# A change to a kernel

A Trainium2 kernel in raw Bass. Each change is traced through the code before it is run; then its result is given, and at the end why.

## The inputs

From the reference program:

~~~python
kernel_name = 'mk_decoder_preln_d1_seqx_r8_5c9738'
~~~

The reference program's inputs, by name, type and shape:

~~~text
x: float32 [4, 512, 128]
ctx_1024: float32 [4, 77, 128]
L0_attn_Wu: float32 [256, 128]
L0_attn_bu: float32 [256]
L0_attn_Wv: float32 [256, 128]
L0_attn_bv: float32 [256]
L0_attn_Wo: float32 [128, 256]
L0_attn_bo: float32 [128]
L0_attn_zero: float32 [8, 1]
L0_attn_pos: float32 [8, 255]
L0_xattn_Wq: float32 [128, 16, 64]
L0_xattn_Wk: float32 [128, 16, 64]
L0_xattn_Wv: float32 [128, 16, 64]
L0_xattn_Wo: float32 [16, 64, 128]
L0_xattn_proj: float32 [128, 64]
L0_ffn_router_w: float32 [8, 128]
L0_ffn_w_gate: float32 [8, 256, 128]
L0_ffn_w_up: float32 [8, 256, 128]
L0_ffn_w_down: float32 [8, 128, 256]
~~~

## The kernel

This version passes the check below. Parts that the changes do not touch are left out, as marked.

~~~python
import concourse.bass as bass
from concourse import mybir
from contextlib import ExitStack
F32 = mybir.dt.float32
F32R = mybir.dt.float32r
BF16 = mybir.dt.bfloat16
I32 = mybir.dt.int32
U32 = mybir.dt.uint32
ALU = mybir.AluOpType
ACT = mybir.ActivationFunctionType
AX = mybir.AxisListType
P = 128
NB = 4
POS = 512
TPB = POS // P
TILES = NB * TPB
D1 = 256
MH, MHD = 8, 32
CTX = 77
H, DH, M = 16, 64, 128
HA = P + 2
G = 4
NG = H // G
UNITS = H // 2
LAG = 3
E, HID = 8, 256
TOKENS = NB * POS
TOPK = 2
CAP = TOKENS
ROW = P + 2
PAD_ROW = E * CAP
BLOCKS = 40
RING = 8
EARLY = 2 * RING
LATE = BLOCKS - EARLY
EBITS = 3
LN_EPS = 1e-5
RMS_EPS = 1e-8
RELU_EPS = 1e-3
RATIO = float(M) ** -0.5
NO_DEST = TOPK * TOKENS
def decoder_kernel(nc, x, ctxT, wuv, bu, bv, woaT, bo, coef, wkv, wqo, projT, router, wgu, wd,
                   out, xs, ys):
    with ExitStack() as ctx:
        def sb(name, shape, dt=F32, stack=ctx):
            return stack.enter_context(nc.sbuf_tensor(name, shape, dt))
        def sem(name):
            return ctx.enter_context(nc.semaphore(name))
        X = sb("X", [P, TILES, P])
# ... lines 50 to 68 left out
        before = sb("before", [P, P], BF16)
# ... lines 70 to 78 left out
            def sa(name, shape, dt=F32):
                return sb(name, shape, dt, first)
# ... lines 81 to 105 left out
            xnT_lo = sa("xnT_lo", [P, POS], F32R)
            v_hist = sa("v_hist", [P, NB, 2, POS])
            u_sb = sa("u_sb", [P, 2, POS])
            ln1 = sa("ln1", [P, 9, TILES])
            p_half = sa("p_half", [P, TILES])
            p_mone = sa("p_mone", [P, TILES])
        V_EPS, RSTD, STD, RMS, INV, SCALE, ONE_RSTD, NEG_SHIFT, SHIFT = range(9)
        wgu_hi = sb("wgu_hi", [P, E, 2 * HID], F32R)
        wgu_lo = sb("wgu_lo", [P, E, 2 * HID], F32R)
        wd_hi = sb("wd_hi", [P, E, HID], F32R)
        wd_lo = sb("wd_lo", [P, E, HID], F32R)
        rows = sb("rows", [P, TOPK, TPB, ROW])
        y3T = sb("y3T", [P, POS])
        l_sub = sb("l_sub", [P, TPB, E])
        l_exp = sb("l_exp", [P, TPB, E])
        l_sum = sb("l_sum", [P, TPB])
        prob = sb("prob", [P, TPB, E])
        top_v = sb("top_v", [P, TPB, 8])
        top_i = sb("top_i", [P, TPB, 8], U32)
        top_f = sb("top_f", [P, TPB, TOPK])
# ... lines 126 to 144 left out
        with ExitStack() as second:
            def sc(name, shape, dt=F32):
                return sb(name, shape, dt, second)
            relu_z = sc("relu_z", [P, 2, POS])
            q = sc("q", [P, 2, POS])
            q_hi = sc("q_hi", [P, 4, POS], F32R)
            q_lo = sc("q_lo", [P, 4, POS], F32R)
            rden = sc("rden", [P, 2, TPB])
            wgu_raw = sc("wgu_raw", [P, 2, 2 * HID])
            wd_raw = sc("wd_raw", [P, 2, HID])
        xb = sb("xb", [P, RING, ROW])
        meta = sb("meta", [P, RING, 2], I32)
        xT_hi = sb("xT_hi", [P, 2, P], F32R)
        xT_lo = sb("xT_lo", [P, 2, P], F32R)
        silu_g = sb("silu_g", [P, 2, HID])
        hid = sb("hid", [P, 2, HID])
        hT_hi = sb("hT_hi", [P, 2, HID], F32R)
        hT_lo = sb("hT_lo", [P, 2, HID], F32R)
        yo = sb("yo", [P, RING, P])
        y_back = sb("y_back", [P, TOPK, NB, POS])
        bank = [ctx.enter_context(nc.psum_tensor(f"bank{i}", [P, POS], F32)) for i in range(2)]
        num = ctx.enter_context(nc.psum_tensor("num", [P, TPB, POS], F32))
        bank += [num[:, i, :] for i in range(4)]
        bank += [ctx.enter_context(nc.psum_tensor(f"bank{i}", [P, POS], F32)) for i in (6, 7)]
        bank = [b if i in (2, 3, 4, 5) else b[:, :] for i, b in enumerate(bank)]
        uv_bank, kv_bank, ks_bank, o_bank, t_bank = bank[0:2], bank[2:4], bank[4:6], bank[6], bank[7]
        fold_bank = uv_bank + ks_bank
        z_bank = bank[0:2]
        ld_x = [sem(f"ld_x{n}") for n in range(NB)]
        ld_proj, ld_wqo, ld_ctx, ld_wuv = map(sem, ("ld_proj", "ld_wqo", "ld_ctx", "ld_wuv"))
        ld_wkv = [sem(f"ld_wkv{g}") for g in range(NG)]
        ld_small, ld_woa = map(sem, ("ld_small", "ld_woa"))
        ld_moe = [sem("ld_moe_even"), sem("ld_moe_odd")]
        filled = sem("filled")
        waits_passed = sem("waits_passed")
        consts = sem("consts")
        stats_done = sem("stats_done")
        moments_done = sem("moments_done")
        ln1_step = sem("ln1_step")
        ctx_hi_done, ctx_lo_done = sem("ctx_hi_done"), sem("ctx_lo_done")
        wuv_hi_done, wuv_lo_done = sem("wuv_hi_done"), sem("wuv_lo_done")
# ... lines 186 to 203 left out
            sem, ("ln3_stats", "ln3_moments", "ln3_step", "y3_done", "y3T_done", "y3_twice"))
        logits_full, exp_done, rank_full = sem("logits_full"), sem("exp_done"), sem("rank_full")
        route = sem("route")
        dest_done, sent = sem("dest_done"), sem("sent")
        moe_hi_done, moe_split = sem("moe_hi_done"), sem("moe_split")
        table_step = sem("table_step")
        ld_xb = [sem(f"ld_xb{j}") for j in range(RING)]
        meta_done, tx_full, xT_hi_done, xT_lo_done = map(sem, ("meta_done", "tx_full", "xT_hi_done", "xT_lo_done"))
        gu_full, silu_done, hid_done = sem("gu_full"), sem("silu_done"), sem("hid_done")
        th_full, hT_hi_done, hT_lo_done = sem("th_full"), sem("hT_hi_done"), sem("hT_lo_done")
        dn_full, yo_done = sem("dn_full"), sem("yo_done")
        y_sent = [sem(f"y_sent{j}") for j in range(RING)]
        ld_y = [sem(f"ld_y{n}") for n in range(NB)]
        add_step = sem("add_step")
        stored = sem("stored")
        block = ctx.enter_context(nc.Block())
        def t_job(kind, n):
            order = [("xn", 0)]
            for m in range(1, NB):
                order += [("xn", m), ("out", m - 1), ("y2", m - 1)]
            order += [("out", NB - 1), ("y2", NB - 1)]
            return order.index((kind, n))
        def split_matmul(ps, a_hi, a_lo, b_hi, b_lo, start=True, stop=True):
            nc.tensor.matmul(ps, a_hi, b_hi, start=start, stop=False)
            nc.tensor.matmul(ps, a_hi, b_lo, start=False, stop=False)
            return nc.tensor.matmul(ps, a_lo, b_hi, start=False, stop=stop)
        def batch(t, n):
            return t[:, n, :] if isinstance(n, int) else t[:, bass.ds(n, 1), :].rearrange("p a c -> p (a c)")
        def tile_of(n, t):
            return X[:, TPB * n + t, :] if isinstance(n, int) else \
                X[:, bass.ds(n * TPB + t, 1), :].rearrange("p a c -> p (a c)")
# ... lines 235 to 238 left out
        FILL_ROWS = xs_blocks.shape[1]
        CONSTS = 16 + RING
        PE_MIXER, PE_OUT, PE_Y2, ACT_Y2, DVE_Y2, POOL_LN2 = 1, 2, 6, 6, 3, 2
        SPLIT = (3, 4, 6, 7, 9, 10, 12, 13)
        DVE_SPLIT = tuple(k - 2 for k in SPLIT)
        POOL_NORM = 3
        SCATTER = (13, 13, 14, 15)
        LATE_LO = (13, 14, 15)
        EARLY_LO = H - len(LATE_LO)
        DVE_NORM = 1
        DVE_ROUTE = (3, 4, 5, 5, 6, 6, 7, 7, 9, 9)
        ACT_Y3 = 6
        ACT_EXP = 8
        PE_Y3, PE_LOGITS, PE_RANKS = 6, 7, 12
        ROUTE_STEPS = 24
        TAKEN_STEP = 16
        FILLS = 3 * 16
        ROWS_EARLY, WORDS_EARLY, ROWS_LATE, WORDS_LATE = 21, 24, 50, 53
        LN1_STEPS = 10
        gu_bank, tx_bank, th_bank, dn_bank = bank[0:2], bank[2], bank[3:5], bank[5]
        def wait_past(eng, semaphore, value):
            if not isinstance(value, int) or value > 0:
                eng.wait_ge(semaphore, value)
        def wait_lo(eng, n, h):
            if h < 0:
                n, h = n - 1, h + H
            if isinstance(n, int) and n < 0:
                return
            if h in LATE_LO:
                eng.wait_ge(q_lo_late, n * len(LATE_LO) + LATE_LO.index(h) + 1)
            else:
                eng.wait_ge(q_lo_done, n * EARLY_LO + h + 1)
        def over_batches(eng, body, end):
            body(0, None)
            with eng.Fori(1, NB - 1) as n:
                body(n, n - 1)
            body(NB - 1, NB - 2)
            end()
        def wait_alone(eng, semaphore, value):
            eng.wait_ge(semaphore, value)
            if not isinstance(value, int):
                eng.sem_inc(waits_passed, 1)
        def pipeline(eng, stages, window=None, beside=None, late=None):
            depth = max(lag for lag, _ in stages)
            def tick(i, j):
                for lag, fn in stages:
                    s = i * RING + (j - lag)
                    if not isinstance(s, int) or 0 <= s < BLOCKS:
                        fn(s, (j - lag) % RING, i + (j - lag) // RING, *((j - lag,) if window else ()))
            for i in range(EARLY // RING):
                if window:
                    window(i)
                for j in range(RING):
                    tick(i, j)
                    for step in (beside or {}).get(i * RING + j, ()):
                        step()
            if late:
                late()
            with eng.Fori(EARLY // RING, BLOCKS // RING) as i:
                if window:
                    window(i)
                for j in range(RING):
                    tick(i, j)
            if window:
                window(BLOCKS // RING)
            for j in range(depth):
                tick(BLOCKS // RING, j)
        @block.sync
        def _(sp):
# ... lines 308 to 312 left out
            sp.dma_start(wuv_sb, wuv).then_inc(ld_wuv, 16)
            for dst, src in ((bias_v[:, :], bv), (bias_u[:, :], bu), (bias_o[:, :], bo), (coef_sb[:, :, :], coef)):
                sp.dma_start(dst, src).then_inc(ld_small, 16)
            sp.dma_start(router_sb[:, :], router).then_inc(ld_small, 16)
            sp.dma_start(woa_sb[:, :, :], woaT).then_inc(ld_woa, 16)
            sp.wait_ge(consts, CONSTS)
            for a in range(0, FILL_ROWS, 43):
                sp.dma_start(xs_blocks[:, a:a + 43, :],
                             pad_row[:, :].unsqueeze(1).broadcast_to([P, 43, ROW])).then_inc(filled, 16)
            sp.wait_ge(wq_lo_done, NG)
            sp.wait_ge(o_full, NB)
            sp.wait_ge(ks_free, UNITS * NB)
            for e in range(E):
                if e >= 2:
                    sp.wait_ge(moe_split, 2 * (e - 1))
                sp.dma_start(wgu_raw[:, e % 2, :], wgu[:, e, :]).then_inc(ld_moe[e % 2], 16)
                sp.dma_start(wd_raw[:, e % 2, :], wd[:, e, :]).then_inc(ld_moe[e % 2], 16)
            sp.wait_ge(table_step, ROWS_EARLY)
            sp.wait_ge(sent, 16 * TOPK * TPB * (NB - 1))
            sp.wait_ge(num_done, NB * H * TPB)
            def load_block(s, j, reused):
                row = sp.value_load(table[0:1, bass.ds(s, 1)], min_val=0, max_val=PAD_ROW)
                if reused:
                    sp.wait_ge(tx_full, s - RING + 1)
                    sp.wait_ge(meta_done, s - RING + 1)
                sp.dma_start(xb[:, j, :], xs[bass.ds(row, P), :]).then_inc(ld_xb[j], 16)
            for j in range(RING):
                load_block(j, j, False)
# ... lines 341 to 361 left out
            def const(ins):
                ins.then_inc(consts, 1)
                made.append(ins)
# ... lines 365 to 413 left out
            def split(dst_hi, dst_lo, src, done, count):
                g.tensor_copy(dst_hi, src).then_inc(done, 1)
                pool.wait_ge(done, count + 1)
                g.tensor_tensor(dst_lo, src, dst_hi, ALU.subtract).then_inc(done, 1)
            pool.wait_ge(ld_woa, 16)
            split(woa_hi[:, :, :], woa_lo[:, :, :], woa_sb[:, :, :], woa_split, 0)
            def ln_rstd(var_ap, step_sem, count):
                g.tensor_scalar(var_eps[:, :], var_ap, LN_EPS, None, ALU.add).then_inc(step_sem, 1)
                pool.wait_ge(step_sem, count + 1)
                g.tensor_tensor(rstd[:, :], var_eps[:, :], p_mhalf[:, 0:TPB], ALU.pow).then_inc(step_sem, 1)
            def ln2(n):
                pool.wait_ge(ln2_moments, TPB * (n + 1))
                ln_rstd(moments_b[:, :, 1], ln2_step, 2 * n)
# ... lines 427 to 448 left out
            def third_norm(m):
                wait_alone(pool, ln3_moments, m * TPB + TPB)
                g.tensor_scalar(var_eps[:, :], moments_b[:, :, 1], LN_EPS, None, ALU.add).then_inc(ln3_step, 1)
                if not isinstance(m, int) or m > 0:
                    wait_alone(pool, sent, m * 16 * TOPK * TPB)
                pool.wait_ge(ln3_step, m * 2 + 1)
                g.tensor_tensor(rstd[:, :], var_eps[:, :], p_mhalf[:, 0:TPB], ALU.pow).then_inc(ln3_step, 1)
                g.tensor_copy(rows[:, :, :, P].bitcast(I32),
                              batch4(dest, m).rearrange("p a k t -> p (a k) t")).then_inc(dest_done, 1)
            def batch4(t, m):
                return t[:, m:m + 1, :, :] if isinstance(m, int) else t[:, bass.ds(m, 1), :, :]
            def scatter(m, t):
                if t == 0:
                    pool.wait_ge(dest_done, m + 1)
                    pool.sem_inc(waits_passed, 1)
                    wait_alone(pool, y3_twice, m + 1)
                    wait_alone(pool, route, m * ROUTE_STEPS + ROUTE_STEPS + 1)
                for k in range(TOPK):
                    g.indirect_dma_start(
                        out=xs, out_offset=bass.IndirectOffsetOnAxis(ap=slot_i[:, t, k:k + 1], axis=0),
                        in_=rows[:, k, t, :], in_offset=None).then_inc(sent, 16)
# ... lines 470 to 483 left out
            def last_routing():
                third_norm(NB - 1)
            over_batches(pool, attention, last_routing)
            def take_meta(s, j, turn):
                wait_alone(pool, ld_xb[j], turn * 16 + 16)
                if not isinstance(s, int) or s >= RING:
                    wait_alone(pool, y_sent[j], turn * 16)
                g.tensor_copy(meta[:, j, :], xb[:, j, P:P + 2].bitcast(I32)).then_inc(meta_done, 1)
            def send(s, j, turn):
                wait_alone(pool, yo_done, s + 1)
                g.indirect_dma_start(
                    out=ys, out_offset=bass.IndirectOffsetOnAxis(ap=meta[:, j, 0:1], axis=0),
                    in_=yo[:, j, :], in_offset=None, bounds_check=NO_DEST - 1, oob_is_err=False).then_inc(y_sent[j], 16)
# ... lines 497 to 499 left out
        def _(act):
# ... lines 501 to 504 left out
            def copy(dst, src, **kw):
                return a.activation(dst, src, ACT.Copy, **kw)
# ... lines 507 to 518 left out
            def y2T_high(n):
                act.wait_ge(t_full, t_job("y2", n) + 1)
                copy(y2T_hi[:, n, :], t_bank).then_inc(y2T_hi_done, 1)
            def mixer_output(n):
                act.wait_ge(o_full, n + 1)
                if n:
                    act.wait_ge(t_full, t_job("out", n - 1) + 1)
                a.activation(outT[:, :], o_bank, ACT.Identity, bias=bias_o[:, 0:1]).then_inc(outT_done, 1)
            def wq_high(g):
                act.wait_ge(wq_full, g + 1)
                copy(feat_hi[:, POS * g:POS * (g + 1)], uv_bank[g % 2], scale=RATIO).then_inc(wq_hi_done, 1)
            for n in range(NB):
                def values(i):
                    f = NG * n + i
                    act.wait_ge(vw_full, f + 1)
                    if f >= 2:
                        act.wait_ge(ks_full, 2 * (f - 1))
                    copy(vw[:, i % 2, :, 0:P], kv_bank[1][0:CTX, :].rearrange("p (h d) -> p h d", h=G)).then_inc(vw_done, 1)
                def kvw_high(u):
                    act.wait_ge(ks_full, UNITS * n + u + 1)
                    copy(kvw_hi[:, n, 2 * HA * u:2 * HA * (u + 1)], ks_bank[u % 2][:, 0:2 * HA]).then_inc(ks_hi_done, 1)
                values(0)
                act.wait_ge(t_full, t_job("xn", n) + 1)
                if n:
                    act.wait_ge(uv_full, 4 * n)
                copy(xnT_hi[:, :], t_bank).then_inc(xnT_hi_done, 1)
                values(1)
                for i in range(4):
# ... lines 547 to 569 left out
                if n:
                    act.wait_ge(o_full, n)
                copy(o_hi[:, :, :], acc[:, n % 2, :, :]).then_inc(o_hi_done, 1)
            wq_high(2)
            wq_high(3)
# ... lines 575 to 577 left out
            def q_high(f, slot):
                act.wait_ge(q_done, f + 1)
                wait_past(act, num_done, (f - 3) * TPB)
                copy(q_hi[:, slot % 4, :], q[:, slot % 2, :]).then_inc(q_hi_done, 1)
            def turned_rows(m):
                act.wait_ge(tb_full, m + 1)
                copy(y3T[:, :], t_bank).then_inc(y3T_done, 1)
            def second_rows(m):
                act.wait_ge(y3_done, m * TPB + TPB)
                copy(rows[:, 1, :, 0:P], rows[:, 0, :, 0:P]).then_inc(y3_twice, 1)
            def exponentials(m):
                act.wait_ge(route, m * ROUTE_STEPS + 3)
                a.activation(l_exp[:, :, :], l_sub[:, :, :], ACT.Exp).then_inc(exp_done, 1)
            def attention(n, m):
                for k in range(H):
                    f = n * H + k
                    act.wait_ge(z_full, f + 1)
                    wait_past(act, q_done, f - 1)
                    a.activation(relu_z[:, k % 2, :], z_bank[k % 2], ACT.Relu).then_inc(relu_done, 1)
                    if k or m is not None:
                        q_high(f - 1, (k - 1) % H)
                    wait_lo(act, n, k - 2)
                    act.wait_ge(relu_done, f + 1)
                    copy(q[:, k % 2, :], relu_z[:, k % 2, :], bias=RELU_EPS).then_inc(q_done, 1)
                    if m is None and k in SPLIT:
                        e = SPLIT.index(k)
                        act.wait_ge(ld_moe[e % 2], 32 * (e // 2 + 1))
                        copy(wgu_hi[:, e, :], wgu_raw[:, e % 2, :]).then_inc(moe_hi_done, 1)
                        copy(wd_hi[:, e, :], wd_raw[:, e % 2, :]).then_inc(moe_hi_done, 1)
                    if m is None and k == PE_MIXER:
                        mixer_output(NB - 1)
                    if m is None and k == ACT_Y2:
                        y2T_high(NB - 1)
                    if m is not None and k == ACT_Y3:
                        turned_rows(m)
                        second_rows(m)
                    if m is not None and k == ACT_EXP:
                        exponentials(m)
            def last_routing():
                q_high(NB * H - 1, H - 1)
            over_batches(act, attention, last_routing)
            a.preload_act_table(ACT.Silu)
            def x_high(s, j, turn):
                act.wait_ge(tx_full, s + 1)
                copy(xT_hi[:, j % 2, :], tx_bank[:, 0:P]).then_inc(xT_hi_done, 1)
            def gate(s, j, turn):
                act.wait_ge(gu_full, s + 1)
                a.activation(silu_g[:, j % 2, :], gu_bank[j % 2][:, 0:HID], ACT.Silu).then_inc(silu_done, 1)
            def h_high(s, j, turn):
                act.wait_ge(th_full, s + 1)
                copy(hT_hi[:, j % 2, :], th_bank[j % 2][:, 0:HID]).then_inc(hT_hi_done, 1)
            def weigh(s, j, turn):
                act.wait_ge(dn_full, s + 1)
                act.wait_ge(meta_done, s + 1)
                a.activation(yo[:, j, :], dn_bank[:, 0:P], ACT.Copy,
                             scale=meta[:, j, 1:2].bitcast(F32)).then_inc(yo_done, 1)
            pipeline(act, [(0, x_high), (1, gate), (2, h_high), (3, weigh)], beside={
                1: [lambda: turned_rows(NB - 1), lambda: second_rows(NB - 1)],
                2: [lambda: a.preload_act_table(ACT.Exp), lambda: exponentials(NB - 1),
                    lambda: a.preload_act_table(ACT.Silu)]})
        @block.vector
        def _(dve):
            v = nc.vector
            def lo(dst, src, hi, scale=1.0, op=ALU.mult):
                return v.scalar_tensor_tensor(dst, src, scale, hi, op, ALU.subtract)
            def first_moments(n):
                dve.wait_ge(ld_x[n], 16)
                for t in range(TPB * n, TPB * (n + 1)):
                    v.bn_stats(stats[:, t, :], X[:, t, :]).then_inc(stats_done, 1)
                dve.wait_ge(stats_done, TPB * (n + 1))
                for t in range(TPB * n, TPB * (n + 1)):
                    v.bn_aggr(moments[:, t, :], stats[:, t, :]).then_inc(moments_done, 1)
            def wk_low(g):
                dve.wait_ge(wk_hi_done, g + 1)
                part = slice(POS * g, POS * (g + 1))
                lo(feat_lo[:, part], fold_bank[g], feat_hi[:, part], RATIO).then_inc(wk_lo_done, 1)
            def wvo_low(g):
                dve.wait_ge(wvo_hi_done, g + 1)
                part = slice(POS * g, POS * (g + 1))
                lo(wvo_lo[:, part], fold_bank[g], wvo_hi[:, part]).then_inc(wvo_lo_done, 1)
            first_moments(0)
            wk_low(0)
# ... lines 660 to 663 left out
            dve.wait_ge(ctx_hi_done, 1)
            lo(ctxT_lo[:, :], ctxT_sb[:, :], ctxT_hi[:, :]).then_inc(ctx_lo_done, 1)
            first_moments(2)
            wvo_low(0)
# ... lines 668 to 671 left out
            dve.wait_ge(wuv_hi_done, 1)
            lo(wuv_lo[:, :], wuv_sb, wuv_hi[:, :]).then_inc(wuv_lo_done, 1)
            dve.wait_ge(ln1_step, LN1_STEPS + 2)
            for t in range(TPB):
                v.tensor_scalar(xn[:, t, :], X[:, t, :], moments[:, t, 0:1], ln1[:, SCALE, t:t + 1],
                                ALU.subtract, ALU.mult).then_inc(xn_done, 1)
            steps = [0]
            def conv(ins):
                steps[0] += 1
                ins.then_inc(conv_step, 1)
            def residual(n):
                dve.wait_ge(t_full, t_job("out", n) + 1)
                dve.wait_ge(shortcut_done, TPB * (n + 1))
                part = X[:, TPB * n:TPB * (n + 1), :].rearrange("p t c -> p (t c)")
                v.tensor_tensor(part, part, t_bank, ALU.add).then_inc(t_free, 1)
                dve.wait_ge(t_free, t_job("out", n) + 1)
                for t in range(TPB):
                    v.bn_stats(stats[:, t, :], X[:, TPB * n + t, :]).then_inc(ln2_stats, 1)
                dve.wait_ge(ln2_stats, TPB * (n + 1))
                for t in range(TPB):
                    v.bn_aggr(moments_b[:, t, :], stats[:, t, :]).then_inc(ln2_moments, 1)
            def second_norm(n):
                dve.wait_ge(ln2_step, 2 * (n + 1))
                for t in range(TPB):
                    v.tensor_scalar(y2[:, t, :], X[:, TPB * n + t, :], moments_b[:, t, 0:1], rstd[:, t:t + 1],
                                    ALU.subtract, ALU.mult).then_inc(y2_done, 1)
            def y2T_low(n):
                dve.wait_ge(y2T_hi_done, n + 1)
                lo(y2T_lo[:, n, :], t_bank, y2T_hi[:, n, :]).then_inc(t_free, 1)
            def wq_low(g):
                dve.wait_ge(wq_hi_done, g + 1)
                part = slice(POS * g, POS * (g + 1))
                lo(feat_lo[:, part], uv_bank[g % 2], feat_hi[:, part], RATIO).then_inc(wq_lo_done, 1)
            for n in range(NB):
                def keys(i):
                    f = NG * n + i
                    dve.wait_ge(kp_full, f + 1)
                    if f >= 2:
                        dve.wait_ge(ks_full, 2 * (f - 1))
                    v.tensor_scalar(kp[:, i % 2, :], kv_bank[0][0:CTX, :], 0.0, RELU_EPS, ALU.max, ALU.add).then_inc(kp_done, 1)
                def kvw_low(u):
                    dve.wait_ge(ks_hi_done, UNITS * n + u + 1)
                    part = slice(2 * HA * u, 2 * HA * (u + 1))
                    lo(kvw_lo[:, n, part], ks_bank[u % 2][:, 0:2 * HA], kvw_hi[:, n, part]).then_inc(ks_free, 1)
                def convolve(m):
                    for j in range(2):
                        if m == n:
                            conv(v.tensor_scalar(acc[:, n % 2, j, :], v_hist[:, 0, j, :], coef_sb[:, j, m:m + 1], None, ALU.mult))
                        else:
                            dve.wait_ge(conv_step, steps[0] - 1)
                            conv(v.scalar_tensor_tensor(acc[:, n % 2, j, :], v_hist[:, n - m, j, :], coef_sb[:, j, m:m + 1],
                                                        acc[:, n % 2, j, :], ALU.mult, ALU.add))
# ... lines 724 to 758 left out
            def over(ap, dim, shape):
                return ap.unsqueeze(dim).broadcast_to(shape)
# ... lines 761 to 764 left out
            def table_steps(first, count, start, stop):
                for make, wait in blocks_table(first, count)[start:stop]:
                    if wait and tcount[0]:
                        dve.wait_ge(table_step, tcount[0])
                    tcount[0] += 1
                    make().then_inc(table_step, 1)
# ... lines 771 to 773 left out
                def tstep(make, wait=True):
                    steps.append((make, wait))
# ... lines 776 to 818 left out
            def weighted_sum(n, h):
                f = n * H + h
                dve.wait_ge(num_done, f * TPB + TPB)
                banks = num[:, 2 * (h % 2):2 * (h % 2) + 2, 0:2 * HA].rearrange("p b (t c) -> p b t c", t=2)
                v.reciprocal(rden[:, h % 2, :].rearrange("p (b t) -> p b t", t=2), banks[:, :, :, P]).then_inc(rden_done, 1)
                wait_past(dve, att_done, f * TPB)
                dve.wait_ge(rden_done, f + 1)
                for t in range(TPB):
                    v.scalar_tensor_tensor(tile_of(n, t), banks[:, t // 2, t % 2, 0:P], rden[:, h % 2, t:t + 1], tile_of(n, t),
                                           ALU.mult, ALU.add).then_inc(att_done, 1)
            def third_moments(m):
                wait_alone(dve, att_done, m * H * TPB + H * TPB)
                for t in range(TPB):
                    v.bn_stats(stats[:, t, :], tile_of(m, t)).then_inc(ln3_stats, 1)
                wait_alone(dve, ln3_stats, m * TPB + TPB)
                for t in range(TPB):
                    v.bn_aggr(moments_b[:, t, :], stats[:, t, :]).then_inc(ln3_moments, 1)
            def third_norm(m):
                dve.wait_ge(ln3_step, m * 2 + 2)
                for t in range(TPB):
                    v.tensor_scalar(rows[:, 0, t, 0:P], tile_of(m, t), moments_b[:, t, 0:1], rstd[:, t:t + 1],
                                    ALU.subtract, ALU.mult).then_inc(y3_done, 1)
            def routing(m):
                count = [0]
                def step(make, wait=True):
                    if wait:
                        wait_alone(dve, route, m * ROUTE_STEPS + count[0] + 1)
                    count[0] += 1
                    make().then_inc(route, 1)
                kk, ke, e3 = [P, TPB, TOPK], [P, TPB, TOPK, E], [P, TPB, E]
                def softmax_start():
                    dve.wait_ge(logits_full, m + 1)
                    step(lambda: v.tensor_reduce(l_max[:, :], logits, AX.X, ALU.max), False)
                    step(lambda: v.tensor_tensor(l_sub[:, :, :], logits, over(l_max[:, :], 2, e3), ALU.subtract))
                def softmax_sum():
                    dve.wait_ge(exp_done, m + 1)
                    step(lambda: v.tensor_reduce(l_sum[:, :], l_exp[:, :, :], AX.X, ALU.add), False)
                    step(lambda: v.reciprocal(l_sum[:, :], l_sum[:, :]))
                def softmax_end():
                    step(lambda: v.tensor_tensor(prob[:, :, :], l_exp[:, :, :], over(l_sum[:, :], 2, e3), ALU.mult))
                def top():
                    for t in range(TPB):
                        step(lambda: v.max(top_v[:, t, :], prob[:, t, :]), t == 0)
                def top_index():
                    for t in range(TPB):
                        step(lambda: v.max_index(top_i[:, t, :], top_v[:, t, :], prob[:, t, :]), t == 0)
                def choose():
                    step(lambda: v.tensor_copy(top_f[:, :, :], top_i[:, :, 0:TOPK]))
                    step(lambda: v.tensor_tensor(chosen[:, :, :, :], over(top_f[:, :, :], 3, ke),
                                                 iota_e[:, :].unsqueeze(1).unsqueeze(1).broadcast_to(ke), ALU.is_equal))
                def take():
                    step(lambda: v.tensor_tensor(taken[:, :, :], chosen[:, :, 0, :], chosen[:, :, 1, :], ALU.add))
                    step(lambda: v.tensor_tensor(w_sum[:, :], top_v[:, :, 0], top_v[:, :, 1], ALU.add), False)
                def weights():
                    step(lambda: v.reciprocal(w_sum[:, :], w_sum[:, :]))
                    step(lambda: v.tensor_tensor(rows[:, :, :, P + 1].rearrange("p k t -> p t k"), top_v[:, :, 0:TOPK],
                                                 over(w_sum[:, :], 2, kk), ALU.mult))
                def slots():
                    dve.wait_ge(rank_full, m + 1)
                    step(lambda: v.tensor_tensor(slot_e[:, :, :], rank, over(base[:, :], 1, e3), ALU.add), False)
                    step(lambda: v.tensor_tensor(slot_k[:, :, :, :], chosen[:, :, :, :], over(slot_e[:, :, :], 2, ke), ALU.mult))
                def places():
                    step(lambda: v.tensor_reduce(slot_f[:, :, :], slot_k[:, :, :, :], AX.X, ALU.add))
                    step(lambda: v.tensor_tensor(base[:, :], base[:, :], total, ALU.add), False)
                    step(lambda: v.tensor_copy(slot_i[:, :, :], slot_f[:, :, :]))
                    assert count[0] == ROUTE_STEPS, count[0]
                return [softmax_start, softmax_sum, softmax_end, top, top_index, choose, take, weights, slots, places]
            def attention(n, m):
# ... lines 887 to 889 left out
                for k in range(H):
                    if k + 2 in LATE_LO:
                        low_part(n, k + 2)
                    if m is None and k == 0:
                        residual(NB - 1)
                    weighted_sum(n, k)
                    if m is None and k == 0:
                        second_norm(NB - 1)
                    if m is None and k == DVE_Y2:
                        y2T_low(NB - 1)
                    if m is None and k in DVE_SPLIT:
                        e = DVE_SPLIT.index(k)
                        dve.wait_ge(moe_hi_done, 2 * e + 2)
                        v.tensor_tensor(wgu_lo[:, e, :], wgu_raw[:, e % 2, :], wgu_hi[:, e, :], ALU.subtract).then_inc(moe_split, 1)
                        v.tensor_tensor(wd_lo[:, e, :], wd_raw[:, e % 2, :], wd_hi[:, e, :], ALU.subtract).then_inc(moe_split, 1)
                    if m is not None:
                        if k == DVE_NORM:
                            third_norm(m)
                        for at, step in steps:
                            if at == k:
                                step()
                        if isinstance(n, int) and k >= H - 6:
                            i = 5 * (k - (H - 6))
                            table_steps(0, EARLY, i, i + 5)
            def low_part(n, h):
                f = n * H + h
                dve.wait_ge(q_hi_done, f + 1)
                wait_past(dve, num_done, (f - 3) * TPB)
                v.tensor_tensor(q_lo[:, h % 4, :], q[:, h % 2, :], q_hi[:, h % 4, :], ALU.subtract).then_inc(q_lo_late, 1)
            def last_routing():
                third_moments(NB - 1)
            over_batches(dve, attention, last_routing)
            def x_low(s, j, turn):
                dve.wait_ge(xT_hi_done, s + 1)
                lo(xT_lo[:, j % 2, :], tx_bank[:, 0:P], xT_hi[:, j % 2, :]).then_inc(xT_lo_done, 1)
            def hidden(s, j, turn):
                dve.wait_ge(silu_done, s + 1)
                v.tensor_tensor(hid[:, j % 2, :], gu_bank[j % 2][:, HID:2 * HID], silu_g[:, j % 2, :], ALU.mult).then_inc(hid_done, 1)
            def h_low(s, j, turn):
                dve.wait_ge(hT_hi_done, s + 1)
                lo(hT_lo[:, j % 2, :], th_bank[j % 2][:, 0:HID], hT_hi[:, j % 2, :]).then_inc(hT_lo_done, 1)
            part = routing(NB - 1)
            pipeline(dve, [(0, x_low), (1, hidden), (2, h_low)], beside={
                0: [lambda: third_norm(NB - 1)], 2: part[0:1], 3: part[1:4], 4: part[4:8], 6: part[8:10],
                **{7 + i: [lambda i=i: table_steps(EARLY, LATE, 8 * i, 8 * i + 8)] for i in range(4)}})
            for n in range(NB):
                dve.wait_ge(ld_y[n], 16 * TOPK)
                part = X[:, TPB * n:TPB * (n + 1), :].rearrange("p t c -> p (t c)")
                for k in range(TOPK):
                    v.tensor_tensor(part, part, y_back[:, k, n, :], ALU.add).then_inc(add_step, 1)
                    if k == 0:
                        dve.wait_ge(add_step, 2 * n + 1)
        @block.tensor
        def _(pe):
            def transposes(dst, srcs):
                for i, src in enumerate(srcs):
                    last = nc.tensor.transpose(dst[:, P * i:P * (i + 1)], src, ident[:, :])
                return last
            pe.wait_ge(ld_proj, 16)
            def project(ps, w, g):
                for h in range(G * g, G * (g + 1)):
                    last = nc.tensor.matmul(ps[:, M * (h % G):M * (h % G + 1)], w[0:DH, h, :], projT_sb[:, :],
                                            start=True, stop=True)
                return last
# ... lines 954 to 957 left out
            for g in range(NG):
                pe.wait_ge(wk_lo_done, g + 1)
                for h in range(G * g, G * (g + 1)):
                    last = nc.tensor.matmul(fold_bank[g][:, P * (h % G):P * (h % G + 1)], wkv_sb[DH:P, h, :],
                                            wqo_sb[DH:P, h, :], start=True, stop=True)
                last.then_inc(wvo_full, 1)
            def turn(kind, n):
                if t_job(kind, n):
                    pe.wait_ge(t_free, t_job(kind, n))
            def out_back(n):
                pe.wait_ge(outT_done, n + 1)
                turn("out", n)
                transposes(t_bank, [outT[:, P * t:P * (t + 1)] for t in range(TPB)]).then_inc(t_full, 1)
            def mixer_out(n):
                pe.wait_ge(o_lo_done, n + 1)
                if n == 0:
                    pe.wait_ge(woa_split, 2)
                else:
                    pe.wait_ge(outT_done, n)
                for j in range(2):
                    last = split_matmul(o_bank, woa_hi[:, j, :], woa_lo[:, j, :], o_hi[:, j, :], o_lo[:, j, :],
                                        start=j == 0, stop=j == 1)
                last.then_inc(o_full, 1)
            def y2_back(n):
                pe.wait_ge(y2_done, TPB * (n + 1))
                turn("y2", n)
                transposes(t_bank, [y2[:, t, :] for t in range(TPB)]).then_inc(t_full, 1)
            for n in range(NB):
                c_hi, c_lo = (c[:, CTX * n:CTX * (n + 1)] for c in (ctxT_hi, ctxT_lo))
                def context(i):
# ... lines 988 to 991 left out
                    if f:
                        pe.wait_ge(kp_done, f)
                    split_matmul(kv_bank[0][0:CTX, :], c_hi, c_lo, feat_hi[:, part], feat_lo[:, part]).then_inc(kp_full, 1)
                    if n == 0:
                        pe.wait_ge(wvo_lo_done, i + 1)
                    if f:
                        pe.wait_ge(vw_done, f)
                    split_matmul(kv_bank[1][0:CTX, :], c_hi, c_lo, wvo_hi[:, part], wvo_lo[:, part]).then_inc(vw_full, 1)
                def kvw(u):
                    job = UNITS * n + u
                    if job >= 2:
                        pe.wait_ge(ks_free, job - 1)
                    pe.wait_ge(kp_done, NG * n + u // 2 + 1)
                    pe.wait_ge(vw_done, NG * n + u // 2 + 1)
                    for i in range(2):
                        h = 2 * (u % 2) + i
                        last = nc.tensor.matmul(ks_bank[u % 2][:, HA * i:HA * (i + 1)], kp[:, (u // 2) % 2, M * h:M * (h + 1)],
                                                vw[:, (u // 2) % 2, h, :], start=True, stop=True)
                    last.then_inc(ks_full, 1)
                if n == 0:
                    pe.wait_ge(ctx_lo_done, 1)
# ... lines 1013 to 1050 left out
            def features(n, h):
                wait_past(pe, relu_done, n * H + h - 1)
                part = slice(M * h, M * (h + 1))
                split_matmul(z_bank[h % 2], feat_hi[:, part], feat_lo[:, part], batch(y2T_hi, n), batch(y2T_lo, n)
                             ).then_inc(z_full, 1)
            def numerators(n, h):
                f = n * H + h
                wait_lo(pe, n, h)
                kh, kl = (batch(k[:, :, HA * h:HA * (h + 1)], n) for k in (kvw_hi, kvw_lo))
                for t in range(TPB):
                    part = slice(P * t, P * (t + 1))
                    if t % 2 == 0:
                        wait_past(pe, att_done, (f - 2) * TPB + t + 2)
                    split_matmul(num[:, 2 * (h % 2) + t // 2, HA * (t % 2):HA * (t % 2 + 1)], q_hi[:, h % 4, part], q_lo[:, h % 4, part], kh, kl).then_inc(num_done, 1)
            def turn_rows(m):
                pe.wait_ge(y3_done, m * TPB + TPB)
                transposes(t_bank, [rows[:, 0, t, 0:P] for t in range(TPB)]).then_inc(tb_full, 1)
            def router_logits(m):
                pe.wait_ge(y3T_done, m + 1)
                pe.wait_ge(route, m * ROUTE_STEPS + 1)
                for t in range(TPB):
                    last = nc.tensor.matmul(o_bank[:, E * t:E * (t + 1)], y3T[:, P * t:P * (t + 1)], router_sb[:, :],
                                            start=t == 0, stop=t == TPB - 1, skip_group_check=True)
                last.then_inc(logits_full, 1)
            def ranks(m):
                pe.wait_ge(route, m * ROUTE_STEPS + TAKEN_STEP + 1)
                nc.tensor.matmul(o_bank[:, 64:64 + TPB * E], before[:, :], taken[:, :, :].rearrange("p t e -> p (t e)"),
                                 start=True, stop=False, skip_group_check=True)
                for t in range(TPB):
                    if t + 1 < TPB:
                        nc.tensor.matmul(o_bank[:, 64 + E * (t + 1):64 + E * TPB].rearrange("p (a e) -> p a e", e=E), ones_bf[:, :],
                                         taken[:, t, :].unsqueeze(1).broadcast_to([P, TPB - 1 - t, E]),
                                         start=False, stop=False, skip_group_check=True)
                    last = nc.tensor.matmul(o_bank[:, 128:128 + E], ones_bf[:, :], taken[:, t, :],
                                            start=False, stop=t == TPB - 1, skip_group_check=True)
                last.then_inc(rank_full, 1)
            def attention(n, m):
                for k in range(H):
# ... lines 1089 to 1106 left out
                            router_logits(m)
                        if k == PE_RANKS:
                            ranks(m)
            def last_routing():
                for h in range(H - LAG, H):
                    numerators(NB - 1, h)
            over_batches(pe, attention, last_routing)
            pe.wait_ge(table_step, WORDS_EARLY)
            pe.wait_ge(att_done, NB * H * TPB)
            pe.wait_ge(moe_split, 2 * E)
            def turn_x(s, j, turn, offset):
                pe.wait_ge(ld_xb[j], turn * 16 + 16)
                wait_past(pe, xT_lo_done, s)
                nc.tensor.transpose(tx_bank[:, 0:P], xb[:, j, 0:P], ident[:, :]).then_inc(tx_full, 1)
            def gate_up(s, j, turn, offset):
                e = expert(offset)
                pe.wait_ge(xT_lo_done, s + 1)
                if not isinstance(s, int) or s >= 2:
                    pe.wait_ge(hid_done, s - 1)
                split_matmul(gu_bank[j % 2], xT_hi[:, j % 2, :], xT_lo[:, j % 2, :], batch_r(wgu_hi, e), batch_r(wgu_lo, e)
                             ).then_inc(gu_full, 1)
            def turn_h(s, j, turn, offset):
                pe.wait_ge(hid_done, s + 1)
                if not isinstance(s, int) or s >= 2:
                    pe.wait_ge(hT_lo_done, s - 1)
                transposes(th_bank[j % 2], [hid[:, j % 2, P * c:P * (c + 1)] for c in range(2)]).then_inc(th_full, 1)
            def down(s, j, turn, offset):
                e = expert(offset)
                pe.wait_ge(hT_lo_done, s + 1)
                wait_past(pe, yo_done, s)
                for c in range(2):
                    part = slice(P * c, P * (c + 1))
                    last = split_matmul(dn_bank[:, 0:P], hT_hi[:, j % 2, part], hT_lo[:, j % 2, part],
                                        wd_hi[:, bass.ds(e, 1), part].rearrange("p a c -> p (a c)"),
                                        wd_lo[:, bass.ds(e, 1), part].rearrange("p a c -> p (a c)"),
                                        start=c == 0, stop=c == 1)
                last.then_inc(dn_full, 1)
            words = []
            def load_experts(i):
                words[:] = [pe.value_load(word_of[0:1, bass.ds(w, 1)]) if not isinstance(w, int) or 0 <= w < BLOCKS // RING
                            else None for w in (i - 1, i)]
            def expert(offset):
                word = words[0] if offset < 0 else words[1]
                return ((word >> (EBITS * (offset % RING))) & (E - 1)).with_bounds(min_val=0, max_val=E - 1)
            def batch_r(t, e):
                return t[:, bass.ds(e, 1), :].rearrange("p a c -> p (a c)")
# ... lines 1153 to 1155 left out
def kernel(**inputs):
# ... lines 1157 to 1179 left out
    for name, a in arrays.items():
        feed["in_" + name] = np.ascontiguousarray(a)
        args.append(nc.dram_tensor("in_" + name, a.shape, F32, kind="ExternalInput").ap())
    out = nc.dram_tensor("out", (NB, POS, P), F32, kind="ExternalOutput").ap()
    dispatched = nc.dram_tensor("dispatched", (PAD_ROW + P, ROW), F32, kind="Internal").ap()
    expert_out = nc.dram_tensor("expert_out", (TOPK * TOKENS, P), F32, kind="Internal").ap()
# ... lines 1186 to 1189 left out
~~~

## The check

Each version is built for the chip and then run in the instruction-level simulator with its race detector on. The run must end, and the outputs must be finite and agree with the reference within bounds. A version can fail by a data race, a semaphore race, a deadlock, NaN or inf, wrong values, a read of memory that it has not written, or a refusal by the build. The simulator fills memory that was never written with NaN and refuses most reads of bytes that still belong to an earlier tile.

## Change 1, to the kernel above

~~~diff
--- before.py
+++ after.py
@@ -112,8 +112,7 @@
         V_EPS, RSTD, STD, RMS, INV, SCALE, ONE_RSTD, NEG_SHIFT, SHIFT = range(9)
         wgu_hi = sb("wgu_hi", [P, E, 2 * HID], F32R)
         wgu_lo = sb("wgu_lo", [P, E, 2 * HID], F32R)
-        wd_hi = sb("wd_hi", [P, E, HID], F32R)
-        wd_lo = sb("wd_lo", [P, E, HID], F32R)
+        wd_sb = sb("wd_sb", [P, E, HID])
         rows = sb("rows", [P, TOPK, TPB, ROW])
         y3T = sb("y3T", [P, POS])
         l_sub = sb("l_sub", [P, TPB, E])
@@ -151,15 +150,13 @@
             q_lo = sc("q_lo", [P, 4, POS], F32R)
             rden = sc("rden", [P, 2, TPB])
             wgu_raw = sc("wgu_raw", [P, 2, 2 * HID])
-            wd_raw = sc("wd_raw", [P, 2, HID])
         xb = sb("xb", [P, RING, ROW])
         meta = sb("meta", [P, RING, 2], I32)
         xT_hi = sb("xT_hi", [P, 2, P], F32R)
         xT_lo = sb("xT_lo", [P, 2, P], F32R)
         silu_g = sb("silu_g", [P, 2, HID])
         hid = sb("hid", [P, 2, HID])
-        hT_hi = sb("hT_hi", [P, 2, HID], F32R)
-        hT_lo = sb("hT_lo", [P, 2, HID], F32R)
+        hT = sb("hT", [P, 2, HID])
         yo = sb("yo", [P, RING, P])
         y_back = sb("y_back", [P, TOPK, NB, POS])
         bank = [ctx.enter_context(nc.psum_tensor(f"bank{i}", [P, POS], F32)) for i in range(2)]
@@ -173,7 +170,7 @@
         ld_x = [sem(f"ld_x{n}") for n in range(NB)]
         ld_proj, ld_wqo, ld_ctx, ld_wuv = map(sem, ("ld_proj", "ld_wqo", "ld_ctx", "ld_wuv"))
         ld_wkv = [sem(f"ld_wkv{g}") for g in range(NG)]
-        ld_small, ld_woa = map(sem, ("ld_small", "ld_woa"))
+        ld_small, ld_woa, ld_wd = map(sem, ("ld_small", "ld_woa", "ld_wd"))
         ld_moe = [sem("ld_moe_even"), sem("ld_moe_odd")]
         filled = sem("filled")
         waits_passed = sem("waits_passed")
@@ -210,7 +207,7 @@
         ld_xb = [sem(f"ld_xb{j}") for j in range(RING)]
         meta_done, tx_full, xT_hi_done, xT_lo_done = map(sem, ("meta_done", "tx_full", "xT_hi_done", "xT_lo_done"))
         gu_full, silu_done, hid_done = sem("gu_full"), sem("silu_done"), sem("hid_done")
-        th_full, hT_hi_done, hT_lo_done = sem("th_full"), sem("hT_hi_done"), sem("hT_lo_done")
+        th_full, hT_done = sem("th_full"), sem("hT_done")
         dn_full, yo_done = sem("dn_full"), sem("yo_done")
         y_sent = [sem(f"y_sent{j}") for j in range(RING)]
         ld_y = [sem(f"ld_y{n}") for n in range(NB)]
@@ -322,11 +319,11 @@
             sp.wait_ge(wq_lo_done, NG)
             sp.wait_ge(o_full, NB)
             sp.wait_ge(ks_free, UNITS * NB)
+            sp.dma_start(wd_sb[:, :, :], wd).then_inc(ld_wd, 16)
             for e in range(E):
                 if e >= 2:
-                    sp.wait_ge(moe_split, 2 * (e - 1))
+                    sp.wait_ge(moe_split, e - 1)
                 sp.dma_start(wgu_raw[:, e % 2, :], wgu[:, e, :]).then_inc(ld_moe[e % 2], 16)
-                sp.dma_start(wd_raw[:, e % 2, :], wd[:, e, :]).then_inc(ld_moe[e % 2], 16)
             sp.wait_ge(table_step, ROWS_EARLY)
             sp.wait_ge(sent, 16 * TOPK * TPB * (NB - 1))
             sp.wait_ge(num_done, NB * H * TPB)
@@ -601,9 +598,8 @@
                     copy(q[:, k % 2, :], relu_z[:, k % 2, :], bias=RELU_EPS).then_inc(q_done, 1)
                     if m is None and k in SPLIT:
                         e = SPLIT.index(k)
-                        act.wait_ge(ld_moe[e % 2], 32 * (e // 2 + 1))
+                        act.wait_ge(ld_moe[e % 2], 16 * (e // 2 + 1))
                         copy(wgu_hi[:, e, :], wgu_raw[:, e % 2, :]).then_inc(moe_hi_done, 1)
-                        copy(wd_hi[:, e, :], wd_raw[:, e % 2, :]).then_inc(moe_hi_done, 1)
                     if m is None and k == PE_MIXER:
                         mixer_output(NB - 1)
                     if m is None and k == ACT_Y2:
@@ -623,15 +619,15 @@
             def gate(s, j, turn):
                 act.wait_ge(gu_full, s + 1)
                 a.activation(silu_g[:, j % 2, :], gu_bank[j % 2][:, 0:HID], ACT.Silu).then_inc(silu_done, 1)
-            def h_high(s, j, turn):
+            def keep_hT(s, j, turn):
                 act.wait_ge(th_full, s + 1)
-                copy(hT_hi[:, j % 2, :], th_bank[j % 2][:, 0:HID]).then_inc(hT_hi_done, 1)
+                copy(hT[:, j % 2, :], th_bank[j % 2][:, 0:HID]).then_inc(hT_done, 1)
             def weigh(s, j, turn):
                 act.wait_ge(dn_full, s + 1)
                 act.wait_ge(meta_done, s + 1)
                 a.activation(yo[:, j, :], dn_bank[:, 0:P], ACT.Copy,
                              scale=meta[:, j, 1:2].bitcast(F32)).then_inc(yo_done, 1)
-            pipeline(act, [(0, x_high), (1, gate), (2, h_high), (3, weigh)], beside={
+            pipeline(act, [(0, x_high), (1, gate), (2, keep_hT), (3, weigh)], beside={
                 1: [lambda: turned_rows(NB - 1), lambda: second_rows(NB - 1)],
                 2: [lambda: a.preload_act_table(ACT.Exp), lambda: exponentials(NB - 1),
                     lambda: a.preload_act_table(ACT.Silu)]})
@@ -899,9 +895,8 @@
                         y2T_low(NB - 1)
                     if m is None and k in DVE_SPLIT:
                         e = DVE_SPLIT.index(k)
-                        dve.wait_ge(moe_hi_done, 2 * e + 2)
+                        dve.wait_ge(moe_hi_done, e + 1)
                         v.tensor_tensor(wgu_lo[:, e, :], wgu_raw[:, e % 2, :], wgu_hi[:, e, :], ALU.subtract).then_inc(moe_split, 1)
-                        v.tensor_tensor(wd_lo[:, e, :], wd_raw[:, e % 2, :], wd_hi[:, e, :], ALU.subtract).then_inc(moe_split, 1)
                     if m is not None:
                         if k == DVE_NORM:
                             third_norm(m)
@@ -925,11 +920,8 @@
             def hidden(s, j, turn):
                 dve.wait_ge(silu_done, s + 1)
                 v.tensor_tensor(hid[:, j % 2, :], gu_bank[j % 2][:, HID:2 * HID], silu_g[:, j % 2, :], ALU.mult).then_inc(hid_done, 1)
-            def h_low(s, j, turn):
-                dve.wait_ge(hT_hi_done, s + 1)
-                lo(hT_lo[:, j % 2, :], th_bank[j % 2][:, 0:HID], hT_hi[:, j % 2, :]).then_inc(hT_lo_done, 1)
             part = routing(NB - 1)
-            pipeline(dve, [(0, x_low), (1, hidden), (2, h_low)], beside={
+            pipeline(dve, [(0, x_low), (1, hidden)], beside={
                 0: [lambda: third_norm(NB - 1)], 2: part[0:1], 3: part[1:4], 4: part[4:8], 6: part[8:10],
                 **{7 + i: [lambda i=i: table_steps(EARLY, LATE, 8 * i, 8 * i + 8)] for i in range(4)}})
             for n in range(NB):
@@ -1113,7 +1105,8 @@
             over_batches(pe, attention, last_routing)
             pe.wait_ge(table_step, WORDS_EARLY)
             pe.wait_ge(att_done, NB * H * TPB)
-            pe.wait_ge(moe_split, 2 * E)
+            pe.wait_ge(moe_split, E)
+            pe.wait_ge(ld_wd, 16)
             def turn_x(s, j, turn, offset):
                 pe.wait_ge(ld_xb[j], turn * 16 + 16)
                 wait_past(pe, xT_lo_done, s)
@@ -1128,18 +1121,17 @@
             def turn_h(s, j, turn, offset):
                 pe.wait_ge(hid_done, s + 1)
                 if not isinstance(s, int) or s >= 2:
-                    pe.wait_ge(hT_lo_done, s - 1)
+                    pe.wait_ge(hT_done, s - 1)
                 transposes(th_bank[j % 2], [hid[:, j % 2, P * c:P * (c + 1)] for c in range(2)]).then_inc(th_full, 1)
             def down(s, j, turn, offset):
                 e = expert(offset)
-                pe.wait_ge(hT_lo_done, s + 1)
+                pe.wait_ge(hT_done, s + 1)
                 wait_past(pe, yo_done, s)
                 for c in range(2):
                     part = slice(P * c, P * (c + 1))
-                    last = split_matmul(dn_bank[:, 0:P], hT_hi[:, j % 2, part], hT_lo[:, j % 2, part],
-                                        wd_hi[:, bass.ds(e, 1), part].rearrange("p a c -> p (a c)"),
-                                        wd_lo[:, bass.ds(e, 1), part].rearrange("p a c -> p (a c)"),
-                                        start=c == 0, stop=c == 1)
+                    last = nc.tensor.matmul(dn_bank[:, 0:P], hT[:, j % 2, part],
+                                            wd_sb[:, bass.ds(e, 1), part].rearrange("p a c -> p (a c)"),
+                                            start=c == 0, stop=c == 1)
                 last.then_inc(dn_full, 1)
             words = []
             def load_experts(i):
~~~

### Trace

1. The hunks, in order.
 - `wd_hi`, `wd_lo` (F32R, 8 × 256 × 4 = 8192 B each per partition) become one F32 `wd_sb` of 8192 B.
 - `wd_raw` (2048 B) leaves the `second` stack.
 - `hT_hi`, `hT_lo` become one F32 `hT` of 2048 B.
 - Semaphore `ld_wd` is new; `hT_done` replaces `hT_hi_done` and `hT_lo_done`.
 - SP loads all of `wd` once, and its `moe_split` wait becomes `e - 1`.
 - ACT waits on `ld_moe` in units of 16 and drops the `wd_hi` copy; `h_high` becomes `keep_hT`.
 - DVE waits `moe_hi_done` at `e + 1`, drops `wd_lo`, and loses stage `h_low`.
 - PE waits `moe_split` at `E` and `ld_wd` at 16; `turn_h` and `down` use `hT_done`; `down` issues one F32 matmul per chunk.

2. Expert weight counts. Each even or odd `ld_moe` now gets 16 per expert. Expert 0 needs 16, expert 2 needs 32, expert 7 needs 16 × (7 // 2 + 1) = 64 on the odd one, its fourth load. Could a later load satisfy an earlier wait? Expert 2's load is issued after `moe_split >= 1`, and that increment comes from DVE after `moe_hi_done >= 1`, which is ACT's copy of expert 0 after its own wait. For e = 7 the wait is 6, so expert 5 is fully split. The slot `wgu_raw[:, e % 2]` is therefore free and the count is unambiguous.

3. Does the hi/lo exchange still advance? ACT raises `moe_hi_done` once per expert, 8 in all. DVE at e = 0 needs 1, at e = 7 needs 8. DVE raises `moe_split` once per expert, 8 in all; PE waits `moe_split, E` = 8. The k positions `SPLIT` and `DVE_SPLIT` are unaltered, so DVE at k = 1 still waits on ACT at k = 3, as the relative positions stood. One fewer instruction lies between, and no new wait was put there.

4. Who writes `wd_sb` before `down`? `sp.dma_start(wd_sb[:, :, :], wd).then_inc(ld_wd, 16)` writes all eight experts. The old slices `wd[:, e, :]` into `[P, HID]` show that `wd` is [P, E, HID], so shapes match. PE passes `pe.wait_ge(ld_wd, 16)` before its pipeline. The Trainium skill's DMA page says that only the full 16 means all data landed; the semaphore has one DMA, so 16 is exactly that.

5. Is the F32 matmul legal? Stationary is `hT[:, j % 2, part]`, [128, 128] F32; moving is `wd_sb[:, bass.ds(e, 1), part]` flattened to [128, 128] F32; output is `dn_bank[:, 0:P]`, 512 B in one bank. Both operands are F32, as are `kp` and `vw` in `kvw`. A runtime index on the moving operand was used with `wgu_hi` and `wd_hi`. With `start=c == 0, stop=c == 1`, the first clears and the second adds, which sums the two hidden halves: the Trainium skill's PSUM page gives just this flag order. Full F32 operands do not lose the low part the split carried.

6. Reuse of `th_bank`. `turn_h(s)` overwrites what `keep_hT(s - 2)` read. It waits `hT_done >= s - 1`, which is s - 2's completion: for s = 2, 1; for s = 39, 38. `keep_hT` is now the only reader, since `h_low` is gone. Safe.

7. Reuse of `hT`. `keep_hT(s)` overwrites the slot `down(s - 2)` reads and waits only `th_full >= s + 1`. What orders it after that matmul? ACT runs `weigh(s - 2)` in tick s + 1, before `keep_hT(s)` in tick s + 2, and `weigh` waits `dn_full >= s - 1`. For s = 2 that is `dn_full >= 1`. `down(s)` itself waits `hT_done >= s + 1`, so write before read holds too.

8. What ordering went away with `h_low`? `hidden(s)` overwrites `hid[:, s % 2]`, which `turn_h(s - 2)` reads, and it waits only `silu_done >= s + 1`. Formerly DVE had run `h_low(s - 2)` in tick s, behind `th_full`. Now the path must go through ACT: `gate(s)` is in ACT tick s + 1, and `keep_hT(s - 2)` is in tick s, having waited `th_full >= s - 1`. So `silu_done` at s + 1 implies the transposes of s - 2 finished. For s = 2: `gate(2)` in tick 3 follows `keep_hT(0)` in tick 2. The same path holds across the Fori turn, since the lags stay.

9. The other ring buffers DVE touches. `xT_lo[:, s % 2]` written by `x_low(s)` was read by `gate_up(s - 2)`; `xT_hi_done >= s + 1` comes after ACT's `gate(s - 2)` in tick s - 1, behind `gu_full >= s - 1`. `silu_g` is rewritten by `gate(s)` after `gu_full >= s + 1`, and `gate_up(s)` waited `hid_done >= s - 1`. `gu_bank` rests on the same wait. None needs `h_low`.

10. The end of the DVE pipeline. Depth falls from 2 to 1, so the drain runs j = 0 only: `hidden(39)` at lag 1. `x_low` at s = 40 is skipped by `if not isinstance(s, int) or 0 <= s < BLOCKS`; here s is an int. All forty `hidden` calls run. The `beside` ticks 0 to 10 all lie in the first 16, so they still execute. No printed wait on `hT_hi_done` or `hT_lo_done` remains.

11. Moved addresses in the last phase. From the base of `second`: `relu_z` 0–4096, `q` to 8192, `q_hi` to 16384, `q_lo` to 24576, `rden`, `wgu_raw`. Over it: `xb` 4160 B, `meta` 64, `xT` 2048, `silu_g`, `hid`, `hT` 2048 each, so `yo` is 12416–16512 and `y_back` starts at 16512. `yo` now lies on `q_hi` and a little of `q_lo`; both are read by PE numerators, and `xb` loads wait `num_done, NB * H * TPB`, while PE waits `att_done`. `yo` is written only after `dn_full`. `yo` reuse still goes through `meta_done`, which Pool raises after `y_sent`. `y_back` loads are in left-out lines.

12. Moved addresses over the `first` stack. `wd_sb` sits 32 KiB past its end-of-persistent base, and everything from `rows` to `hT` moves down 8 KiB, `yo` and `y_back` 10 KiB. The earliest DMA into it waits `wq_lo_done`, `o_full` at NB and `ks_free` at UNITS * NB, so key, value, fold and mixer matmuls are over. Could `relu_z` or `q`, written at k = 0, now meet a `first` buffer in use, such as a mixer operand? The deciding declarations are left out, so this cannot be settled and carries only residual risk. Total space shrinks, so no overflow arises.

13. Weighing. No counted wait disagrees, no operand is illegal, and every new name has a writer before its reader. The riskiest new access is `hid` rewritten by DVE without `h_low`; it is closed by ACT's `act.wait_ge(th_full, s + 1)` in `keep_hT` running before the later `gate`. The remaining doubt is a race through the shifted overlay. The forecast is a pass.

Verdict before the run: it passes the check (chance of passing: 77 in 100).

### Result

The version passed the check. It also gave the right result on a Trainium2 chip.

## Why change 1 passed

A near version failed with a data race:

~~~text
RaceCondition: Single-core race (core 0)
WRITE(wd_sb) without proper synchronization with prior op WRITE(wqo_sb) that updates ld_wqo to 16, but this WRITE only waited on ld_wqo >= 0. Both are SDMA packets (numbered per (queue, engine) ring, over the whole run, in the order their producers registered them): prior is packets on HWDGE queue of SP (qSPDynamicHW) engines 0,1,2,3,4,5,6,7,8,9,10,11,12,13,14,15 (#6 on engine 0); current is packets on HWDGE queue of SP (qSPDynamicHW) engines 0,1,2,3,4,5,6,7,8,9,10,11,12,13,14,15 (#17 on engine 0): same ring (engine 0), but no packet from #6 up to (not including) #17 carries DMB or WB, and a b [cut]
[cut]
~~~

From that version to this one:

~~~diff
--- before.py
+++ after.py
@@ -317,8 +317,8 @@
                 sp.dma_start(xs_blocks[:, a:a + 43, :],
                              pad_row[:, :].unsqueeze(1).broadcast_to([P, 43, ROW])).then_inc(filled, 16)
-            sp.dma_start(wd_sb[:, :, :], wd).then_inc(ld_wd, 16)
             sp.wait_ge(wq_lo_done, NG)
             sp.wait_ge(o_full, NB)
             sp.wait_ge(ks_free, UNITS * NB)
+            sp.dma_start(wd_sb[:, :, :], wd).then_inc(ld_wd, 16)
             for e in range(E):
                 if e >= 2:
~~~

The weak point that the message names is the new one-shot load of `wd_sb`, whose bytes overlay an earlier buffer. `wd_sb` is declared after the `first` stack, and the message pairs its write with the write of `wqo_sb`, so the two share bytes; the declaration of `wqo_sb` is left out.

In the passing version the `wd_sb` load follows `sp.wait_ge(wq_lo_done, NG)`, `o_full` and `ks_free`. `wq_lo_done` is raised by DVE after `wq_hi_done`, which ACT raises after `wq_full`; the PE lines that raise `wq_full` and PE's wait on `ld_wqo` are left out, but the printed folds that read `wqo_sb` stand before the `kvw` matmuls that `ks_free` counts. So the load of `wqo_sb` has landed and been used, which the clean run under the race detector bears out.

The near version issues the load above those three waits. SP had then waited on no `ld_wqo` value, as the message says: "only waited on ld_wqo >= 0". Both DMAs are on SP's queue, same ring, #6 and #17, and no packet between carries a barrier. The rule that decides it is in the message and in the Trainium skill's DMA page: two DMAs on one engine that write the same bytes are not ordered by sharing it; a completion wait orders them. The old per-expert loads of `wd_raw` stood behind the same waits. Whether the chip would corrupt data in the near version was not run.

The trace in hindsight. The forecast was right. Step 12 decided it: it placed the load behind `wq_lo_done`, `o_full` and `ks_free`. Step 5 rested on a guess, that `kp` and `vw` are F32, since their declarations are left out. Step 12 left the overlay open, and step 13 ranked `hid` as the riskiest access, although the near run shows the sharper risk was the placement of the `wd_sb` load, which step 4 checked only against its reader. The pass settles the doubt over the shifted overlay for the checked run, and legality of the F32 matmul.

To carry over. When a new DMA fills a buffer that reuses bytes of a released stack, find the completion wait that covers every earlier writer and reader of those bytes before its issue line; sharing a queue with an earlier DMA that wrote them is not enough.
